# A change to a kernel

A Trainium2 kernel in raw Bass. Each change is traced through the code before it is run; then its result is given, and at the end why.

## The inputs

From the reference program:

~~~python
kernel_name = 'mk_xattn_ffn_d1_seqx_r8_7d4d0a'
~~~

The reference program's inputs, by name, type and shape:

~~~text
x: float32 [32, 128, 128]
ctx_1024: float32 [32, 128, 128]
L0_xattn_W_qkv: float32 [128, 3072]
L0_xattn_W_out: float32 [1024, 128]
L0_xattn_b_out: float32 [128]
L0_ffn_Wg: float32 [16, 128]
L0_ffn_bg: float32 [16]
L0_ffn_Wgu: float32 [16, 128, 256]
L0_ffn_bgu: float32 [16, 256]
L0_ffn_Wd: float32 [16, 128, 128]
L0_ffn_bd: float32 [16, 128]
~~~

## The kernel

This version passes the check below. Parts that the changes do not touch are left out, as marked.

~~~python
from contextlib import ExitStack
import concourse.bass as bass
from concourse import mybir
F32 = mybir.dt.float32
F16 = mybir.dt.float16
I32 = mybir.dt.int32
U32 = mybir.dt.uint32
ALU = mybir.AluOpType
ACT = mybir.ActivationFunctionType
AX = mybir.AxisListType
P = 128
HI, LO = 0, 1
TOP = 16.0
TINY = 1e-30
EPS = 1e-5
ALPHA = 1.702
LIMIT = 7.0
NOWHERE = 1 << 20
def xattn_moe_kernel(nc, x, ctx, W_qkv, W_out, b_out, Wg, bg, Wgu, bgu, Wd, bd, out):
    NB, S, D = x.shape
    INNER = W_out.shape[0]
    NE = Wg.shape[0]
    DH = 64
    NH = INNER // DH
    PAIRS = NB // 2
    QUADS = NH // 4
    STEPS = 2 * QUADS
    ALLQ = PAIRS * STEPS
    TOK = NB * S
    ROOM = TOK + P
    ROW = P + 2
    BLOCKS = 2 * TOK // P + NE
    BPAIRS = BLOCKS // 2
    NBUF = 12
    NZ = 6
    VW = DH + 2
    assert S == P and D == P and NE == 16 and STEPS == 8 and BLOCKS == 80
    places = nc.dram_tensor("places", [NE * ROOM + P, ROW], F32, kind="Internal").ap()
    results = nc.dram_tensor("results", [2 * TOK, D], F32, kind="Internal").ap()
    bias_gu_rows = nc.dram_tensor("bias_gu_rows", [2, 2, NE * P], F16, kind="Internal").ap()
    bias_d_rows = nc.dram_tensor("bias_d_rows", [2, NE * P], F16, kind="Internal").ap()
    es = ExitStack()
    with es:
        def sb(name, shape, dt=F32):
            return es.enter_context(nc.sbuf_tensor(name, shape, dt))
        def sem(name):
            return es.enter_context(nc.semaphore(name))
        banks = [es.enter_context(nc.psum_tensor(f"bank{i}", [P, 512], F32)) for i in range(8)]
        score_bank = banks[0:2]
        pt_bank, o_bank, qk_bank, misc_bank, ot_bank, out_bank = banks[2:8]
# ... lines 51 to 138 left out
        GROUPS = (BLOCKS + 2 + 5) // 6
# ... lines 140 to 147 left out
        factors stat stat_agg pool_add rstd_ok under_ok shift_ok xhat_ok ctx_ok x_bias prep_mm prep_hi
        qk_mm qk_copied first_high first_split qk_high act_high act_split qk_split v_mm v_hi misc_free
        score_mm qmax_ok nbias_ok exp_ok pt_mm pt_hi pt_lo pv_mm rsum_ok o_ok ot_mm ot_hi ot_lo out_mm
        x1_ok stat2 stat2_agg rstd2_ok under2_ok shift2_ok y_ok yhalf ylow yT_mm lg_mm rank_mm
        best_ok best_at_ok choice_ok onehot_ok chosen_ok egap_ok
        place_ok next_ok slots_ok denom_ok wgt_ok wgt2_ok row_ok
        table_cols table_mm table_ok cleared
        t_mm t_ok gu_mm gate_ok up_ok sig_ok glu_ok h_ok ht_mm ht_hi ht_lo d_mm z_ok
        sum_ok fin_ok fin_sent""".split()
        s = {n: sem("s_" + n) for n in names}
        block_in = [sem(f"s_block_in{i}") for i in range(NBUF)]
        scattered = [sem(f"s_scattered{i}") for i in range(2)]
        z_sent = [sem(f"s_z_sent{i}") for i in range(NZ)]
        in_w = [sem(f"s_in_w{i}") for i in range(3)]
        in_ctx = [sem(f"s_in_ctx{i}") for i in range(4)]
        in_x = [sem(f"s_in_x{i}") for i in range(2)]
        results_in = [sem(f"s_results_in{i}") for i in range(4)]
        def wait(eng, name, value):
            if not isinstance(value, int) or value > 0:
                eng.wait_ge(s[name], value)
        def wait_alone(eng, name, value):
            wait(eng, name, value)
            if not isinstance(value, int):
                eng.sem_inc(s["carrier"], 1)
        def live(p, r, lag):
            return not isinstance(p, int) or 0 <= p * STEPS + r - lag < ALLQ
        def pair_live(q):
            return not isinstance(q, int) or 0 <= q < PAIRS
        USES = {"YT": -2, "LG": -2, "V0": 1, "V1": 1, "RANK": -2, "PREP": 2, "V2": 1, "V3": 1}
        ORDER = list(USES)
        SPREADS = {(0, "LG"): (2, 1), (1, "RANK"): (3, 2), (PAIRS - 2, "PREP"): (5, 2)}
        def misc_before(p, item):
            if not isinstance(p, int):
                return p * len(ORDER) + (misc_before(2, item) - 2 * len(ORDER))
            before = [(pp, it) for pp in range(p) for it in ORDER]
            before += [(p, it) for it in ORDER[:ORDER.index(item)]]
            return 6 + sum(0 <= pp + USES[it] < PAIRS or (pp, it) in SPREADS for pp, it in before)
        FIRST, LAST = 2, PAIRS - 2
        DIRECT = (1, 4, 6)
        VIA = [t for t in range(8) if t not in DIRECT]
        def copied_before(q, t):
            return (q - 1) * len(VIA) + sum(k < t for k in VIA)
        def direct_before(q, t):
            return (q - 1) * len(DIRECT) + sum(k < t for k in DIRECT)
        def qk_item(par, t, half):
            which, blk = (t % 4) // 2, 4 * (t // 4) + 2 * (t % 2)
            return qk[:, par, which, half, blk:blk + 2, :]
        def over_pairs(eng, body):
            for p in range(PAIRS + 2):
                body(p, p % 2)
        STAGES = 5
        def block_live(q, lag):
            return not isinstance(q, int) or 0 <= q - lag < BPAIRS
        def over_blocks(eng, body):
            for q in range(NBUF):
                body(q, q, 0)
            with eng.Fori(1, BPAIRS // NBUF) as i:
                for u in range(NBUF):
                    body(i * NBUF + u, u, i)
            for q in range(BPAIRS // NBUF * NBUF, BPAIRS + STAGES):
                body(q, q % NBUF, q // NBUF)
        def wait_sent(eng, q, u, i, lag):
            if not isinstance(q, int) or q >= lag:
                eng.wait_ge(z_sent[(u - lag) % NZ], i * (NBUF // NZ * 32) + 32 * ((u - lag) // NZ + 1))
        halves = payload[:, :, :, :, 0:P].bitcast(F16)
        rows_in = stage[:, 0:NBUF * 2 * ROW].rearrange("p (b t w) -> p b t w", b=NBUF, t=2)
        rows16 = rows_in[:, :, :, 0:P].bitcast(F16)
        t_bank = [banks[0][:, :].bitcast(F16), banks[1][:, :].bitcast(F16)]
        gu_bank, ht_bank, d_bank, table_bank = banks[2:4], banks[4:6], banks[6:8], banks[7]
        r_in = ctx_sb[:, 0:NB, :].rearrange("p (u c b) d -> p u c b d", u=4, c=2)
        gu_stage = stage[:, :].rearrange("p (e f c) -> p c e f", e=NE, c=2)
        d_stage = stage[:, 0:NE * D].rearrange("p (e n) -> p e n", e=NE)
        def d_chunk(p, r):
            return 2 * (p - 2) + r // 4 if 2 <= p < 6 and r in (1, 5) else None
        def gu_chunk(p, r):
            return r if p == PAIRS - 1 else None
        block = es.enter_context(nc.Block())
        DEEP = 4
        CHUNK = DEEP * P
        CHUNKS = TOK // CHUNK
        sorted_rows = places[0:NE * ROOM, :].rearrange("(e r) w -> e r w", e=NE)
        @block.sync
        def _(sp):
            for c in range(3):
                third = slice(c * INNER, (c + 1) * INNER)
                sp.dma_start(stage[:, third], W_qkv[:, third]).then_inc(in_w[c], 16)
            sp.dma_start(x_sb[:, 0:4, :], x[0:4].rearrange("b t d -> t b d")).then_inc(in_x[0], 16)
            for c in range(4):
                sp.wait_ge(in_ctx[c], 16)
            by_head = W_out.rearrange("(h j i c d) n -> h c j i d n", h=2, j=2, i=2, c=2)
            for h in range(2):
                for c in range(2):
                    for i in range(2):
                        at = 3 * INNER + (2 * h + c) * 256
                        sp.dma_start(stage[64 * i:64 * i + 64, at:at + 256].rearrange("d (j n) -> d j n", j=2),
                                     by_head[h, c, :, i].rearrange("j d n -> d j n")).then_inc(s["in_wo"], 16)
            sp.dma_start(x_sb[:, 4:NB, :], x[4:NB].rearrange("b t d -> t b d")).then_inc(in_x[1], 16)
            sp.wait_ge(s["w_lo"], 3)
            sp.dma_start(stage[:, 0:NE * D].rearrange("f (e n) -> f e n", e=NE),
                         Wd.rearrange("e f n -> f e n")).then_inc(s["in_wd"], 16)
            sp.wait_ge(s["blank_ok"], 2)
            for c in range(CHUNKS):
                wait(sp, "cleared", 16 * c)
# ... lines 251 to 276 left out
            for par in range(2):
                sp.wait_ge(scattered[par], 64 * (PAIRS // 2))
            sp.wait_ge(s["cleared"], 16 * (CHUNKS + 1))
            sp.wait_ge(s["blank_in"], 16)
            sp.wait_ge(s["gu_lo"], 8)
            sp.wait_ge(s["table_ok"], 1)
            def load(q, u, i):
                if block_live(q, 0):
                    both = sp.value_load(block_starts[0:1, bass.ds(q, 1)], min_val=0, max_val=1024 * 1024 - 1)
                    wait_sent(sp, q, u, i, NBUF)
                    for t, at in enumerate((both % 1024, both // 1024)):
                        place = nc.s_assert_within(at, 0, NE * ROOM // P, skip_runtime_bounds_check_because="the table holds no other") * P
                        sp.dma_start(rows_in[:, u, t, :], places[bass.ds(place, P), :]).then_inc(block_in[u], 16)
            over_blocks(sp, load)
            for k in range(NZ):
                sp.wait_ge(z_sent[k], 32 * len(range(k, BPAIRS, NZ)))
            res = results.rearrange("(c b p) d -> c p b d", c=2, p=P)
            for g in range(NB // 4):
# ... lines 295 to 299 left out
        def _(act):
# ... lines 301 to 307 left out
            def scale_ctx(q):
                wait(act, "prep_mm", q)
                nc.scalar.activation(xhat[:, 1, :, :], ctx_sb[:, bass.ds(q * 2, 2), :], ACT.Copy,
                                     scale=scale_to[:, 1:2]).then_inc(s["ctx_ok"], 1)
            def normal_rows(q):
                wait(act, "prep_mm", q)
                wait(act, "shift_ok", q - 1)
                for j in range(2):
                    nc.scalar.activation(xhat[:, 0, j, :], x_sb[:, q * 2 + j, :], ACT.Identity, bias=shift[:, j:j + 1],
                                         scale=rstd[:, j:j + 1]).then_inc(s["xhat_ok"], 1)
            act.wait_ge(s["scales"], 1)
            scale_ctx(0)
            for c in range(3):
                third = slice(c * INNER, (c + 1) * INNER)
                nc.scalar.activation(w_qkv[:, HI, third], stage[:, third], ACT.Copy, scale=scale_to[:, 0:1]).then_inc(s["w_hi"], 1)
                if c == 0:
                    act.wait_ge(s["prep_mm"], 1)
                    nc.scalar.activation(xT[:, 0, HI, :], misc_bank[:, :], ACT.Copy).then_inc(s["prep_hi"], 1)
                    scale_ctx(1)
            def copy_qk(q, par, t):
                wait(act, "qk_mm", q * 8 + t + 1)
                if t in DIRECT:
                    wait(act, "score_mm", q * 8 - 8)
                    nc.scalar.activation(qk_item(par, t, HI).rearrange("p i n -> p (i n)"), qk_bank[:, :],
                                         ACT.Copy).then_inc(s["act_high"], 1)
                else:
                    k = copied_before(q, t)
                    wait(act, "qk_split", k - 1)
                    nc.scalar.activation(qkf[:, k % 2, :], qk_bank[:, :], ACT.Copy).then_inc(s["qk_copied"], 1)
            def v_high(q, par, k, bank=misc_bank):
                wait(act, "v_mm", q * 4 + k + 1)
                wait(act, "pv_mm", q * 8 - 12 + 4 * (k // 2))
                nc.scalar.activation(v[:, par, HI, k // 2, 8 * (k % 2):8 * (k % 2) + 8, 0:DH],
                                     bank[:, :].rearrange("p (h d) -> p h d", h=8), ACT.Copy).then_inc(s["v_hi"], 1)
# ... lines 342 to 371 left out
            def steps(p, par):
                for r in range(STEPS):
# ... lines 374 to 414 left out
                    if ORDER[r] == "PREP" and pair_live(p + 2):
                        wait(act, "prep_mm", p + 3)
                        nc.scalar.activation(xT[:, par, HI, :], misc_bank[:, :], ACT.Copy).then_inc(s["prep_hi"], 1)
                    if ORDER[r] == "YT" and pair_live(p - 2):
                        wait(act, "yT_mm", p - 1)
                        nc.scalar.activation(yT[:, :], misc_bank[:, 0:256], ACT.Copy).then_inc(s["misc_free"], 1)
                    if isinstance(p, int):
                        weights_high(p, r)
# ... lines 423 to 449 left out
        def _(pool):
# ... lines 451 to 464 left out
            def inverse_root(ready, count, mean_var, ve, rs, done, adds):
                wait_alone(pool, ready, count)
                nc.gpsimd.tensor_scalar(ve[:, :], mean_var[:, :, 1], EPS, None, ALU.add).then_inc(s["pool_add"], 1)
                wait(pool, "pool_add", adds)
                nc.gpsimd.tensor_tensor(rs[:, :], ve[:, :], minus_half[:, :], ALU.pow).then_inc(s[done], 1)
            def row_shift(q):
                nc.gpsimd.tensor_tensor(under[:, :], zeros[:, 0:2], mv[:, :, 0], ALU.subtract).then_inc(s["under_ok"], 1)
                wait(pool, "rstd_ok", q + 1)
                wait(pool, "under_ok", q - 1)
                nc.gpsimd.tensor_tensor(shift[:, :], under[:, :], rstd[:, :], ALU.mult).then_inc(s["shift_ok"], 1)
            def row_shift2(q):
                nc.gpsimd.tensor_tensor(under2[:, :], zeros[:, 0:2], mv2[:, :, 0], ALU.subtract).then_inc(s["under2_ok"], 1)
                wait(pool, "rstd2_ok", q + 1)
                wait(pool, "under2_ok", q + 1)
                nc.gpsimd.tensor_tensor(shift2[:, :], under2[:, :], rstd2[:, :], ALU.mult).then_inc(s["shift2_ok"], 1)
            def add_b_out(q):
                wait(pool, "xhat_ok", q * 2 + 2)
                for j in range(2):
                    nc.gpsimd.tensor_tensor(x_sb[:, q * 2 + j, :], x_sb[:, q * 2 + j, :], bout_bc[:, :],
                                            ALU.add).then_inc(s["x_bias"], 1)
# ... lines 485 to 494 left out
            def split_qk(q, par, t):
                k = copied_before(q, t)
                each = qkf[:, k % 2, :].rearrange("p (i n) -> p i n", i=2)
                wait(pool, "qk_copied", k + 1)
                if t == 0:
                    wait(pool, "score_mm", q * 8 - 8)
                nc.gpsimd.tensor_tensor(qk_item(par, t, HI), each, zeros[:, :].rearrange("p (i n) -> p i n", i=2),
                                        ALU.add).then_inc(s["qk_high"], 1)
                wait(pool, "qk_high", k + 1)
                nc.gpsimd.tensor_tensor(qk_item(par, t, LO), each, qk_item(par, t, HI), ALU.subtract).then_inc(s["qk_split"], 1)
# ... lines 505 to 510 left out
            def denominators(q):
                wait(pool, "egap_ok", q * 2 + 2)
                nc.gpsimd.tensor_scalar(denom[:, :], egap[:, :], 1.0, None, ALU.add).then_inc(s["denom_ok"], 1)
            def finish_rows(q):
                wait(pool, "wgt_ok", q + 1)
                nc.gpsimd.tensor_tensor(payload[:, q % 2, :, 1, P], payload[:, q % 2, :, 0, P], egap[:, :],
                                        ALU.mult).then_inc(s["wgt2_ok"], 1)
                nc.gpsimd.tensor_copy(payload[:, q % 2, :, :, P + 1].bitcast(I32),
                                      row_no[:, q * 2:q * 2 + 2, :]).then_inc(s["row_ok"], 1)
            def scatter(q, rows):
                wait(pool, "slots_ok", q + 1)
                wait(pool, "wgt2_ok", q + 1)
                wait(pool, "row_ok", q + 1)
                wait(pool, "cleared", 16 * (q // 2 + 1))
                wait(pool, "ylow", q * 2 + 2)
                for j in rows:
                    for c in range(2):
                        nc.gpsimd.indirect_dma_start(
                            out=places, out_offset=bass.IndirectOffsetOnAxis(ap=slots[:, q % 2, 2 * j + c:2 * j + c + 1], axis=0),
                            in_=payload[:, q % 2, j, c, :], in_offset=None).then_inc(scattered[q % 2], 16)
            def adds_before(p):
                if isinstance(p, int):
                    return 2 + sum((pp + 2 < PAIRS) + (0 <= pp - 1 < PAIRS) for pp in range(p))
                return p * 2 + (adds_before(2) - 4)
            def steps(p, par):
                adds = adds_before(p)
                for r in range(STEPS):
# ... lines 538 to 551 left out
                    if r == 7 and pair_live(p - 1):
                        for j in range(2):
                            wait(pool, "yhalf", p * 2 - 1 + j)
                            nc.gpsimd.tensor_tensor(halves[:, 1 - par, j, :, P:2 * P], y[:, j, :].unsqueeze(1).to_broadcast([P, 2, P]),
                                                    halves[:, 1 - par, j, :, 0:P], ALU.subtract).then_inc(s["ylow"], 1)
                    if r == (3 if p >= PAIRS else 6) and pair_live(p - 2):
                        denominators(p - 2)
                    if r == 4 and p >= PAIRS:
                        finish_rows(p - 2)
                    if (p, r) == (PAIRS + 1, 5):
                        scatter(p - 2, (0, 1))
                    if (p, r) == (PAIRS, 6):
                        scatter(p - 2, (1,))
                    if p <= PAIRS and pair_live(p - 3):
                        if r == 0:
                            finish_rows(p - 3)
# ... lines 568 to 570 left out
            def send(q, u, i):
                if block_live(q, 5):
                    for t in range(2):
                        wait_alone(pool, "z_ok", q * 2 - 9 + t)
                        to = rows_in[:, (u + NBUF - 5) % NBUF, t, P + 1:ROW].bitcast(U32)
                        nc.gpsimd.indirect_dma_start(
                            out=results, out_offset=bass.IndirectOffsetOnAxis(ap=to, axis=0),
                            in_=z[:, (u - 5) % NZ, t, :], in_offset=None,
                            bounds_check=2 * TOK - 1, oob_is_err=False).then_inc(z_sent[(u - 5) % NZ], 16)
            over_blocks(pool, send)
        @block.vector
        def _(dve):
            count = [0]
            def link(ins):
                count[0] += 1
                ins.then_inc(s["setup"], 1)
                dve.wait_ge(s["setup"], count[0])
            def magnitude(col, ap):
                nc.vector.tensor_reduce(largest[:, col:col + 1], ap, AX.X, ALU.max,
                                        apply_absolute_value=True).then_inc(s["absmax"], 1)
            parts = [0]
            def part_magnitude(ap):
                nc.vector.tensor_reduce(part_largest[:, parts[0]:parts[0] + 1], ap, AX.X, ALU.max,
                                        apply_absolute_value=True).then_inc(s["part_max"], 1)
                parts[0] += 1
            spreads = [0]
            def row_maxima(bank, n):
                spreads[0] += 1
                dve.wait_ge(s["largest_mm"], spreads[0])
                nc.vector.tensor_reduce(row_max[0:n, :], bank[0:n, 0:P], AX.X, ALU.max).then_inc(s["row_max_ok"], 1)
                dve.wait_ge(s["row_max_ok"], spreads[0])
                nc.vector.tensor_scalar(diag[0:n, 0:n], ident[0:n, 0:n], row_max[0:n, 0:1], None, ALU.mult).then_inc(s["diag_ok"], 1)
                dve.wait_ge(s["spread_mm"], spreads[0])
            def make_scales(a, b, name):
                link(nc.vector.tensor_scalar(top[:, a:b], top[:, a:b], TINY, 1.0 / TOP, ALU.max, ALU.mult))
                link(nc.vector.tensor_copy(scale_from[:, a:b], top[:, a:b]))
                nc.vector.reciprocal(scale_to[:, a:b], scale_from[:, a:b]).then_inc(s[name], 1)
            def prep_stats(q):
                wait_alone(dve, "xhat_ok", q * 2)
                for j in range(2):
                    nc.vector.bn_stats(stats[:, j, :], x_sb[:, q * 2 + j, :]).then_inc(s["stat"], 1)
                for j in range(2):
                    wait_alone(dve, "stat", q * 2 + j + 1)
                    nc.vector.bn_aggr(mv[:, j, :], stats[:, j, :]).then_inc(s["stat_agg"], 1)
            def prep_rows(q):
                wait(dve, "rstd_ok", q + 1)
                wait(dve, "prep_mm", q)
                for j in range(2):
                    nc.vector.tensor_scalar(xhat[:, 0, j, :], x_sb[:, q * 2 + j, :], mv[:, j, 0:1], rstd[:, j:j + 1],
                                            ALU.subtract, ALU.mult).then_inc(s["xhat_ok"], 1)
            def prep_low(q, par, bank=misc_bank):
                wait(dve, "prep_hi", q + 1)
                nc.vector.tensor_tensor(xT[:, par, LO, :], bank[:, :], xT[:, par, HI, :], ALU.subtract).then_inc(s["misc_free"], 1)
            def v_low(q, par, k, bank=misc_bank):
                wait(dve, "v_hi", q * 4 + k + 1)
                heads = slice(8 * (k % 2), 8 * (k % 2) + 8)
                nc.vector.tensor_tensor(v[:, par, LO, k // 2, heads, 0:DH], bank[:, :].rearrange("p (h d) -> p h d", h=8),
                                        v[:, par, HI, k // 2, heads, 0:DH], ALU.subtract).then_inc(s["misc_free"], 1)
            for c in range(3):
                dve.wait_ge(in_w[c], 16)
# ... lines 631 to 645 left out
            def qkv_low(c):
                third = slice(c * INNER, (c + 1) * INNER)
                dve.wait_ge(s["w_hi"], c + 1)
                nc.vector.scalar_tensor_tensor(out=w_qkv[:, LO, third], in0=stage[:, third], scalar=scale_to[:, 0:1],
                                               in1=w_qkv[:, HI, third], op0=ALU.mult, op1=ALU.subtract).then_inc(s["w_lo"], 1)
            def first_low(t):
                dve.wait_ge(s["first_high"], t + 1)
                nc.vector.tensor_tensor(qk_item(0, t, LO), first_bank[t % 2][:, :].rearrange("p (i n) -> p i n", i=2),
                                        qk_item(0, t, HI), ALU.subtract).then_inc(s["first_split"], 1)
            qkv_low(0)
            prep_low(0, 0)
            qkv_low(1)
            first_low(0)
            qkv_low(2)
            first_low(1)
            prep_stats(1)
            first_low(2)
            first_low(3)
            prep_rows(1)
            link(nc.vector.tensor_tensor(fac[:, 1:2], scale_from[:, 0:1], scale_from[:, 1:2], ALU.mult))
            for t in range(4, 8):
                first_low(t)
                if t == 4:
                    link(nc.vector.tensor_tensor(fac[:, 4:5], fac[:, 1:2], scale_from[:, 0:1], ALU.mult))
                    link(nc.vector.tensor_scalar(fac[:, 0:1], fac[:, 4:5], DH ** -0.5, None, ALU.mult))
                    nc.vector.tensor_scalar(fac[:, 2:3], fac[:, 4:5], -DH ** -0.5, None, ALU.mult).then_inc(s["factors"], 1)
                v_low(0, 0, t - 4, first_v_bank[t % 2])
                if t == 5:
                    prep_low(1, 1, ot_bank)
            def largest_of(p, item):
                first, n = SPREADS[p, item]
                row_maxima(misc_bank, n)
                nc.vector.tensor_reduce(top[:, first:first + 1], misc_bank[:, P:P + n], AX.X, ALU.max).then_inc(s["misc_free"], 1)
                dve.wait_ge(s["misc_free"], misc_before(p, item) + 1)
            def with_bias(p, item):
                a = SPREADS[p, item][0]
                largest_of(p, item)
                make_scales(a, a + 1, "scales2")
                dve.wait_ge(s["scales2"], 1 if a == 3 else 2)
            def split(hi, lo, src, scale):
                link(nc.vector.tensor_scalar(hi, src, scale, None, ALU.mult))
                nc.vector.scalar_tensor_tensor(out=lo, in0=src, scalar=scale, in1=hi,
                                               op0=ALU.mult, op1=ALU.subtract).then_inc(s["bias_half"], 1)
            dve.wait_ge(s["in_small"], 16 * 5)
            b_up = bgu_sb[:, :].rearrange("p (f c) -> p f c", c=2)[:, :, 1]
            link(nc.vector.tensor_scalar(b_up, b_up, 1.0, None, ALU.add))
            dve.wait_ge(s["wgT_mm"], 1)
            nc.vector.tensor_copy(wg_T[:, :], out_bank[:, 0:NE]).then_inc(s["wgT_ok"], 1)
            def first_weights(q):
                wait(dve, "denom_ok", q + 1)
                nc.vector.reciprocal(payload[:, q % 2, :, 0, P], denom[:, :]).then_inc(s["wgt_ok"], 1)
            def weight_scales(p, r):
                if (p, r) == (0, ORDER.index("LG")):
                    largest_of(0, "LG")
                    make_scales(2, 3, "scales")
                    dve.wait_ge(s["scales"], 2)
                    link(nc.vector.tensor_tensor(fac[:, 3:4], fac[:, 1:2], scale_from[:, 2:3], ALU.mult))
                if (p, r) == (1, ORDER.index("RANK")):
                    with_bias(1, "RANK")
                    split(bd_half[:, HI, :], bd_half[:, LO, :], bd_sb[:, :], scale_to[:, 3:4])
                if (p, r) == (LAST, ORDER.index("PREP")):
                    with_bias(LAST, "PREP")
                    for c in range(2):
                        split(bgu_half[:, HI, c, :], bgu_half[:, LO, c, :],
                              bgu_sb[:, :].rearrange("p (f c) -> p c f", c=2)[:, c], scale_to[:, 5:6])
            def weights_low(p, r):
                if (p, r) == (0, 0):
                    dve.wait_ge(s["in_wo"], 16 * 8)
                    magnitude(2, stage[:, 3 * INNER:4096])
                if (p, r) == (0, 2):
                    dve.wait_ge(s["wo_hi"], 1)
                    nc.vector.scalar_tensor_tensor(out=w_out[:, LO].rearrange("p b n -> p (b n)"), in0=stage[:, 3 * INNER:4096],
                                                   scalar=scale_to[:, 2:3], in1=w_out[:, HI].rearrange("p b n -> p (b n)"),
                                                   op0=ALU.mult, op1=ALU.subtract).then_inc(s["wo_lo"], 1)
                if p == 0 and r >= 4:
                    dve.wait_ge(s["in_wd"], 16)
                    part_magnitude(stage[:, (r - 4) * 512:(r - 3) * 512])
                if (p, r) == (1, 0):
                    dve.wait_ge(s["part_max"], 11)
                    magnitude(3, part_largest[:, 7:11])
                    magnitude(4, bd_sb[:, :])
                k = d_chunk(p, r)
                if k is not None:
                    two = slice(2 * k, 2 * k + 2)
                    dve.wait_ge(s["d_hi"], k + 1)
                    nc.vector.scalar_tensor_tensor(out=w_d[:, LO, two], in0=d_stage[:, two], scalar=scale_to[:, 3:4], in1=w_d[:, HI, two],
                                                   op0=ALU.mult, op1=ALU.subtract).then_inc(s["d_lo"], 1)
                if 7 <= p < 11 and r in (1, 5):
                    dve.wait_ge(s["in_wgu"], 16)
# ... lines 735 to 739 left out
                    magnitude(6, bgu_sb[:, :])
                k = gu_chunk(p, r)
                if k is not None:
                    e4, half = slice(4 * (k % 4), 4 * (k % 4) + 4), k // 4
                    dve.wait_ge(s["gu_hi"], k + 1)
                    nc.vector.scalar_tensor_tensor(out=w_gu[:, LO, e4, half * P:(half + 1) * P], in0=gu_stage[:, half, e4],
                                                   scalar=scale_to[:, 5:6], in1=w_gu[:, HI, e4, half * P:(half + 1) * P],
                                                   op0=ALU.mult, op1=ALU.subtract).then_inc(s["gu_lo"], 1)
            def steps(p, par):
                for r in range(STEPS):
                    n = p * STEPS + r
                    if live(p, r, 6):
                        wait(dve, "ot_hi", n - 5)
                        nc.vector.tensor_tensor(oT[:, r % 2, LO, :], ot_bank[:, 0:256], oT[:, r % 2, HI, :],
                                                ALU.subtract).then_inc(s["ot_lo"], 1)
                    if live(p, r, 0):
                        wait(dve, "score_mm", n + 1)
                        nc.vector.tensor_reduce(qmax[:, r % 2, :], score_bank[r % 2][:, :].rearrange("p (h k) -> p h k", h=4),
                                                AX.X, ALU.max).then_inc(s["qmax_ok"], 1)
                    if r in (2, 6) and pair_live(p - 1):
                        j = r // 4
                        wait(dve, "out_mm", p * 8 - 4 + 4 * j)
                        wait(dve, "x_bias", p * 2)
                        row = x_sb[:, p * 2 - 2 + j, :]
                        nc.vector.scalar_tensor_tensor(out=row, in0=out_bank[:, 0:P], scalar=fac[:, 3:4], in1=row,
                                                       op0=ALU.mult, op1=ALU.add).then_inc(s["x1_ok"], 1)
                    if r == 2 and pair_live(p - 2):
                        wait_alone(dve, "misc_free", misc_before(p, "V0"))
                        wait(dve, "egap_ok", p * 2 - 4)
                        for j in range(2):
                            nc.vector.max(best[:, j, :], logits[:, j, :]).then_inc(s["best_ok"], 1)
                    if r == 6 and pair_live(p - 1):
                        for j in range(2):
                            wait_alone(dve, "x1_ok", p * 2 - 1 + j)
                            nc.vector.bn_stats(stats2[:, j, :], x_sb[:, p * 2 - 2 + j, :]).then_inc(s["stat2"], 1)
                    if live(p, r, 2):
                        wait(dve, "pt_hi", n - 1)
                        nc.vector.tensor_tensor(pT[:, r % 2, LO, :], pt_bank[:, :], pT[:, r % 2, HI, :],
                                                ALU.subtract).then_inc(s["pt_lo"], 1)
                    weight_scales(p, r)
                    if live(p, r, 3):
                        wait(dve, "pv_mm", n - 2)
                        nc.vector.reciprocal(rsum[:, :], o_bank[:, 0:4 * (DH + 1)].rearrange("p (h w) -> p h w", h=4)[:, :, DH]).then_inc(s["rsum_ok"], 1)
                    if pair_live(p + 1) and r in DIRECT:
                        wait(dve, "act_high", direct_before(p + 1, r) + 1)
                        nc.vector.tensor_tensor(qk_item(1 - par, r, LO), qk_bank[:, :].rearrange("p (i n) -> p i n", i=2),
                                                qk_item(1 - par, r, HI), ALU.subtract).then_inc(s["act_split"], 1)
                    if ORDER[r][0] == "V" and pair_live(p + 1):
                        v_low(p + 1, 1 - par, int(ORDER[r][1]))
                    if r == 0 and pair_live(p + 2):
                        if isinstance(p, int) and p == 0:
                            dve.wait_ge(in_x[1], 16)
                        prep_stats(p + 2)
                    if r == 2 and pair_live(p - 2):
                        for j in range(2):
                            wait_alone(dve, "best_ok", p * 2 - 3 + j)
                            nc.vector.max_index(best_at[:, j, :], best[:, j, :], logits[:, j, :]).then_inc(s["best_at_ok"], 1)
                    if r == 3 and pair_live(p - 2):
                        wait(dve, "best_at_ok", p * 2 - 2)
                        wait(dve, "misc_free", misc_before(p, "RANK"))
                        nc.vector.tensor_copy(choice[:, :].rearrange("p (j k) -> p j k", j=2), best_at[:, :, 0:2]).then_inc(s["choice_ok"], 1)
                        wait(dve, "choice_ok", p - 1)
# ... lines 802 to 807 left out
                    if live(p, r, 3):
                        wait(dve, "rsum_ok", n - 2)
                        wait(dve, "ot_mm", n - 6)
                        nc.vector.tensor_tensor(o_nat[:, (r - 3) % 4, :].rearrange("p (h d) -> p h d", h=4),
                                                o_bank[:, 0:4 * (DH + 1)].rearrange("p (h w) -> p h w", h=4)[:, :, 0:DH],
                                                rsum[:, :].unsqueeze(2).to_broadcast([P, 4, DH]), ALU.mult).then_inc(s["o_ok"], 1)
                    if r == 4 and p >= PAIRS:
                        first_weights(p - 2)
                    if ORDER[r] == "RANK" and pair_live(p - 2):
                        wait(dve, "rank_mm", p - 1)
                        now = next_place[:, par, :]
                        nc.vector.tensor_tensor(place_all, misc_bank[:, 0:2 * NE].rearrange("p (j e) -> p j e", j=2),
                                                now.unsqueeze(1).to_broadcast([P, 2, NE]), ALU.add).then_inc(s["place_ok"], 1)
                        nc.vector.tensor_tensor(next_place[:, 1 - par, :], misc_bank[:, 2 * NE:3 * NE], now, ALU.add).then_inc(s["next_ok"], 1)
                        wait(dve, "place_ok", p - 1)
                        nc.vector.tensor_tensor(picked[:, :, :].rearrange("p (j k) e -> p j k e", j=2),
                                                onehot[:, :, :].rearrange("p (j k) e -> p j k e", j=2),
                                                place_all.unsqueeze(2).to_broadcast([P, 2, 2, NE]), ALU.mult).then_inc(s["misc_free"], 1)
                    if r == 3 and pair_live(p - 2):
                        wait(dve, "onehot_ok", p - 1)
# ... lines 828 to 830 left out
                    if r == 5 and pair_live(p - 2):
                        wait(dve, "misc_free", misc_before(p, "RANK") + 1)
                        with nc.allow_low_precision(reason="one whole number and zeros, exact"):
                            nc.vector.tensor_reduce(slots[:, par, :], picked[:, :, :], AX.X, ALU.add).then_inc(s["slots_ok"], 1)
                    if r == 7 and pair_live(p - 1):
                        if not isinstance(p, int) or p > 2:
                            dve.wait_ge(scattered[1 - par], (p - 2 + par) * 32)
                        for j in range(2):
                            wait(dve, "y_ok", p * 2 - 1 + j)
                            nc.vector.tensor_copy(halves[:, 1 - par, j, :, 0:P], y[:, j, :].unsqueeze(1).to_broadcast([P, 2, P])).then_inc(s["yhalf"], 1)
                    if r == 7 and p < PAIRS and pair_live(p - 2):
                        first_weights(p - 2)
                    if ORDER[r] == "PREP" and pair_live(p + 2):
                        prep_low(p + 2, par)
                    if ORDER[r] == "LG" and pair_live(p - 2):
                        wait(dve, "lg_mm", p - 1)
                        nc.vector.tensor_tensor(logits[:, :, :], misc_bank[:, 0:2 * NE].rearrange("p (j e) -> p j e", j=2),
                                                bg_bc[:, :].unsqueeze(1).to_broadcast([P, 2, NE]), ALU.add).then_inc(s["misc_free"], 1)
                    if isinstance(p, int):
                        weights_low(p, r)
            over_pairs(dve, steps)
            final = next_place[:, PAIRS % 2, :]
            dve.wait_ge(s["misc_free"], misc_before(PAIRS + 2, "V0"))
            counts, blocks, upto, passed, mine, first = (blocks_f[:, k, :] for k in range(6))
            link(nc.vector.scalar_tensor_tensor(out=counts, in0=expert_no[:, :], scalar=-float(ROOM), in1=final, op0=ALU.mult, op1=ALU.add))
            link(nc.vector.tensor_scalar(blocks_i[:, :], counts, float(P - 1), None, ALU.add))
            link(nc.vector.tensor_scalar(blocks_i[:, :], blocks_i[:, :], 7, None, ALU.logical_shift_right))
            link(nc.vector.tensor_copy(blocks, blocks_i[:, :]))
            link(nc.vector.memset(first, 1.0))
            link(nc.vector.tensor_tensor_scan(upto, first, blocks, 0.0, ALU.mult, ALU.add))
            link(nc.vector.tensor_scalar(passed, upto, part_no[:, 0:1], None, ALU.is_le))
            link(nc.vector.tensor_tensor(mine, passed, blocks, ALU.mult))
            link(nc.vector.tensor_reduce(table_f[:, 0:1], passed, AX.X, ALU.add))
            link(nc.vector.tensor_reduce(table_f[:, 2:3], mine, AX.X, ALU.add))
            link(nc.vector.tensor_tensor(table_f[:, 3:4], part_no[:, :], table_f[:, 2:3], ALU.subtract))
            link(nc.vector.scalar_tensor_tensor(out=table_f[:, 1:2], in0=table_f[:, 0:1], scalar=float(ROOM // P), in1=table_f[:, 3:4],
                                                op0=ALU.mult, op1=ALU.add))
            link(nc.vector.tensor_scalar(table_f[:, 1:2], table_f[:, 1:2], float(NE * ROOM // P), None, ALU.min))
            nc.vector.tensor_scalar(table_f[:, 0:1], table_f[:, 0:1], float(NE - 1), None, ALU.min).then_inc(s["table_cols"], 1)
            dve.wait_ge(s["table_mm"], 1)
            starts = table_bank[0:1, P:2 * P].rearrange("o (b t) -> o b t", t=2)
# ... lines 872 to 912 left out
        def _(pe):
            def three(dst, a_hi, a_lo, b_hi, b_lo, start=True, stop=True):
                nc.tensor.matmul(dst, a_hi, b_hi, start=start, stop=False)
                nc.tensor.matmul(dst, a_hi, b_lo, start=False, stop=False)
                return nc.tensor.matmul(dst, a_lo, b_hi, start=False, stop=stop)
            def prep(q, bank=misc_bank):
                wait(pe, "xhat_ok", q * 2 + 2)
                wait(pe, "ctx_ok", q + 1)
                for w in range(2):
                    for j in range(2):
                        last = nc.tensor.transpose(bank[:, (2 * w + j) * P:(2 * w + j + 1) * P], xhat[:, w, j, :], ident[:, :])
                last.then_inc(s["prep_mm"], 1)
            def project_qk(q, par, t, bank=qk_bank):
                which, blk = (t % 4) // 2, 4 * (t // 4) + 2 * (t % 2)
                src = slice(which * 256, which * 256 + 256)
                if q == 0:
                    wait(pe, "first_split", t - 1)
                elif q == 1 and t == 0:
                    wait(pe, "first_split", 8)
                elif (t - 1) % 8 in DIRECT:
                    wait(pe, "act_split", direct_before(q, t))
                else:
                    wait(pe, "qk_copied", copied_before(q, t))
                for i in range(2):
                    col = which * INNER + (blk + i) * P
                    last = three(bank[:, i * 256:i * 256 + 256], w_qkv[:, HI, col:col + P], w_qkv[:, LO, col:col + P],
                                 xT[:, par, HI, src], xT[:, par, LO, src])
                last.then_inc(s["qk_mm"], 1)
            def project_v(par, k, bank=misc_bank):
                tok = slice(256 + (k // 2) * P, 256 + (k // 2) * P + P)
                cols = slice(2 * INNER + (k % 2) * 512, 2 * INNER + (k % 2) * 512 + 512)
                three(bank[:, :], xT[:, par, HI, tok], xT[:, par, LO, tok], w_qkv[:, HI, cols], w_qkv[:, LO, cols]
                      ).then_inc(s["v_mm"], 1)
            spreads = [0]
            def spread(bank, first, n):
                spreads[0] += 1
                pe.wait_ge(s["absmax"], first + n)
                nc.tensor.transpose(bank[0:n, 0:P], largest[:, first:first + n], ident[:, :]).then_inc(s["largest_mm"], 1)
                pe.wait_ge(s["diag_ok"], spreads[0])
                nc.tensor.matmul(bank[:, P:P + n], ones2[0:n, :], diag[0:n, 0:n], start=True, stop=True).then_inc(s["spread_mm"], 1)
            pe.wait_ge(s["consts"], 7)
            spread(score_bank[0], 0, 2)
            pe.wait_ge(s["in_small"], 16 * 5)
            nc.tensor.transpose(out_bank[:, 0:NE], wg_nat[:, :], ident[0:NE, 0:NE]).then_inc(s["wgT_mm"], 1)
            prep(0)
            wait(pe, "misc_free", 1)
            for t in range(8):
                pe.wait_ge(s["w_lo"], min(t // 2 + 1, 3))
                project_qk(0, 0, t, first_bank[t % 2])
                if t >= 4:
                    wait(pe, "misc_free", max(t - 4, 1))
                    project_v(0, t - 4, first_v_bank[t % 2])
                if t == 5:
                    prep(1, ot_bank)
            pe.wait_ge(s["ones_v"], 2)
            def scores(par, r, n):
                j, half, odd = r // 4, (r // 2) % 2, r % 2
                rows, tok = slice(64 * odd, 64 * odd + 64), slice(j * P, j * P + P)
                wait(pe, "exp_ok", n - 1)
                for k in range(4):
                    a = [qk[rows, par, 0, h, 4 * half + k, tok] for h in range(2)]
                    b = [qk[rows, par, 1, h, 4 * half + k, tok] for h in range(2)]
                    last = three(score_bank[r % 2][:, k * P:(k + 1) * P], a[HI], a[LO], b[HI], b[LO])
                last.then_inc(s["score_mm"], 1)
            def steps(p, par):
                for r in range(STEPS):
                    if isinstance(p, int) and (p, r) == (1, 0):
                        pe.wait_ge(s["wgT_ok"], 1)
                    n = p * STEPS + r
                    if live(p, r, 0):
                        if r in (0, 2):
                            if p == 0:
                                wait(pe, "first_split", 4 + 2 * r)
                            else:
                                wait(pe, "qk_split", copied_before(p, 4 + 2 * r))
                                wait(pe, "act_split", direct_before(p, 4 + 2 * r))
                        scores(par, r, n)
                    if live(p, r, 2):
                        wait(pe, "exp_ok", n - 1)
                        wait(pe, "pt_lo", n - 2)
                        for k in range(4):
                            last = nc.tensor.transpose(pt_bank[:, k * P:(k + 1) * P], probs[:, r % 2, k, :], ident[:, :])
                        last.then_inc(s["pt_mm"], 1)
                    if pair_live(p + 1):
                        project_qk(p + 1, 1 - par, r)
                    item = ORDER[r]
                    if isinstance(p, int) and (p, item) in SPREADS:
                        wait(pe, "misc_free", misc_before(p, item))
                        spread(misc_bank, *SPREADS[p, item])
                    elif pair_live(p + USES[item]):
                        wait(pe, "misc_free", misc_before(p, item))
                        if item[0] == "V":
                            project_v(1 - par, int(item[1]))
                        elif item == "PREP":
                            prep(p + 2)
                        elif item == "RANK":
                            wait(pe, "chosen_ok", p - 1)
                            c0, c1 = chosen16[:, 0, :], chosen16[:, 1, :]
                            nc.tensor.matmul(misc_bank[:, 0:NE], before16[:, :], c0, start=True, stop=True)
                            for at, first in ((NE, before16), (2 * NE, ones16)):
                                nc.tensor.matmul(misc_bank[:, at:at + NE], first[:, :], c1, start=True, stop=False)
                                last = nc.tensor.matmul(misc_bank[:, at:at + NE], ones16[:, :], c0, start=False, stop=True)
                            last.then_inc(s["rank_mm"], 1)
                        elif item == "YT":
                            wait(pe, "y_ok", p * 2 - 2)
                            for j in range(2):
                                last = nc.tensor.transpose(misc_bank[:, j * P:(j + 1) * P], y[:, j, :], ident[:, :])
                            last.then_inc(s["yT_mm"], 1)
                        else:
                            for j in range(2):
                                last = nc.tensor.matmul(misc_bank[:, j * NE:(j + 1) * NE], yT[:, j * P:(j + 1) * P], wg_T[:, :],
                                                        start=True, stop=True)
                            last.then_inc(s["lg_mm"], 1)
                    if live(p, r, 3):
                        vp = par if r >= 3 else 1 - par
                        rr = (r - 3) % STEPS
                        j, half, odd = rr // 4, (rr // 2) % 2, rr % 2
                        wait(pe, "pt_lo", n - 2)
                        wait(pe, "o_ok", n - 3)
                        if r == 3 and isinstance(p, int) and p < 2:
                            wait(pe, "misc_free", 6 if p == 0 else misc_before(0, "V3") + 1)
                        for k in range(4):
                            head, tok = 8 * half + 2 * k + odd, slice(k * P, k * P + P)
# ... lines 1036 to 1044 left out
                    if live(p, r, 6):
                        wait(pe, "ot_lo", n - 5)
                        if isinstance(p, int) and (p, r) == (0, 6):
                            pe.wait_ge(s["wo_lo"], 1)
                        if r % 4 == 2:
# ... lines 1050 to 1060 left out
            def fill(bank, n):
                for k in range(n):
                    nc.tensor.matmul(bank[:, :], ones16[:, :], w_qkv[:, HI, 0:512], start=True, stop=True)
# ... lines 1064 to 1067 left out
            def plus_bias(dst, a_hi, a_lo, b_hi, b_lo, bias):
                nc.tensor.matmul(dst, ones16[:, :], bias, start=True, stop=False)
                return three(dst, a_hi, a_lo, b_hi, b_lo, start=False)
            known = {}
            def load_experts(v, i):
                g = (v + 1) // 3
                if g not in known:
                    six = pe.value_load(expert_groups[0:1, bass.ds(i * (NBUF // 3) + g, 1)], min_val=0, max_val=NE ** 6 - 1)
                    known[g] = [six // NE ** k % NE for k in range(6)]
            def experts_of(v):
                g, at = (v + 1) // 3, 2 * ((v + 1) % 3)
                return known[g][at:at + 2]
            def expert_steps(q, u, i):
                if u == 0:
# ... lines 1082 to 1084 left out
                if block_live(q, 0):
# ... lines 1086 to 1091 left out
                    last.then_inc(s["t_mm"], 1)
                    if isinstance(q, int) and q < 4:
                        fill(ht_bank[0], (14, 2, 2, 2)[q])
                if block_live(q, 1):
# ... lines 1096 to 1123 left out
_INS = ["x", "ctx_1024", "L0_xattn_W_qkv", "L0_xattn_W_out", "L0_xattn_b_out", "L0_ffn_Wg", "L0_ffn_bg",
        "L0_ffn_Wgu", "L0_ffn_bgu", "L0_ffn_Wd", "L0_ffn_bd"]
def kernel(**inputs):
# ... lines 1127 to 1132 left out
    for name in _INS:
        a = _np.ascontiguousarray(inputs[name])
        arrays[f"in_{name}_dram"] = a
        args.append(nc.dram_tensor(f"in_{name}_dram", a.shape, _mybir.dt.from_np(a.dtype), kind="ExternalInput").ap())
    shape = inputs["x"].shape
    args.append(nc.dram_tensor("out_0_dram", shape, _mybir.dt.float32, kind="ExternalOutput").ap())
# ... lines 1139 to 1142 left out
~~~

## The check

Each version is built for the chip and then run in the instruction-level simulator with its race detector on. The run must end, and the outputs must be finite and agree with the reference within bounds. A version can fail by a data race, a semaphore race, a deadlock, NaN or inf, wrong values, a read of memory that it has not written, or a refusal by the build. The simulator fills memory that was never written with NaN and refuses most reads of bytes that still belong to an earlier tile. The race detector takes semaphore waits and drains, with what follows from them, as order. Queue order serves between TensorE's matmuls and transposes, except in the row-tile case below; on another engine it does not order a compute instruction's write after an earlier compute instruction's read, whatever the distance. It also counts as data races, when nothing orders them, two engines on one PSUM bank and 32-partition quadrant, reads included; two matmuls from different row tiles of one tiling mode into one bank and quadrant; and two Pool instructions in which different Q7 cores both read or both write the same 16 partitions, the cores being counted from each operand's start partition. A wait on an engine's compute instruction covers its earlier compute instructions. Most reads of SBUF or PSUM bytes last written under another tensor's name are refused, padding included.

## Change 1, to the kernel above

~~~diff
--- before.py
+++ after.py
@@ -175,14 +175,19 @@
             return not isinstance(q, int) or 0 <= q < PAIRS
         USES = {"YT": -2, "LG": -2, "V0": 1, "V1": 1, "RANK": -2, "PREP": 2, "V2": 1, "V3": 1}
         ORDER = list(USES)
-        SPREADS = {(0, "LG"): (2, 1), (1, "RANK"): (3, 2), (PAIRS - 2, "PREP"): (5, 2)}
+        SPREADS = {(0, "LG"): (2, 1), (1, "RANK"): (3, 2)}
+        BESIDE = {(11, "V0"): (5, 2)}
         def misc_before(p, item):
+            if isinstance(p, int):
+                beside = sum((pp, ORDER.index(it)) <= (p, ORDER.index(item)) for pp, it in BESIDE)
+                return items_before(p, item) + beside
+            return items_before(p, item)
+        def items_before(p, item):
             if not isinstance(p, int):
-                return p * len(ORDER) + (misc_before(2, item) - 2 * len(ORDER))
+                return p * len(ORDER) + (items_before(2, item) - 2 * len(ORDER))
             before = [(pp, it) for pp in range(p) for it in ORDER]
             before += [(p, it) for it in ORDER[:ORDER.index(item)]]
             return 6 + sum(0 <= pp + USES[it] < PAIRS or (pp, it) in SPREADS for pp, it in before)
-        FIRST, LAST = 2, PAIRS - 2
         DIRECT = (1, 4, 6)
         VIA = [t for t in range(8) if t not in DIRECT]
         def copied_before(q, t):
@@ -220,7 +225,7 @@
         def d_chunk(p, r):
             return 2 * (p - 2) + r // 4 if 2 <= p < 6 and r in (1, 5) else None
         def gu_chunk(p, r):
-            return r if p == PAIRS - 1 else None
+            return 2 * (p - 12) + r // 4 if 12 <= p < 16 and r in (1, 5) else None
         block = es.enter_context(nc.Block())
         DEEP = 4
         CHUNK = DEEP * P
@@ -673,12 +678,12 @@
                 if t == 5:
                     prep_low(1, 1, ot_bank)
             def largest_of(p, item):
-                first, n = SPREADS[p, item]
+                first, n = BESIDE[p, item] if (p, item) in BESIDE else SPREADS[p, item]
                 row_maxima(misc_bank, n)
                 nc.vector.tensor_reduce(top[:, first:first + 1], misc_bank[:, P:P + n], AX.X, ALU.max).then_inc(s["misc_free"], 1)
-                dve.wait_ge(s["misc_free"], misc_before(p, item) + 1)
+                dve.wait_ge(s["misc_free"], misc_before(p, item) + ((p, item) in SPREADS))
             def with_bias(p, item):
-                a = SPREADS[p, item][0]
+                a = 5 if (p, item) in BESIDE else 3
                 largest_of(p, item)
                 make_scales(a, a + 1, "scales2")
                 dve.wait_ge(s["scales2"], 1 if a == 3 else 2)
@@ -703,8 +708,8 @@
                 if (p, r) == (1, ORDER.index("RANK")):
                     with_bias(1, "RANK")
                     split(bd_half[:, HI, :], bd_half[:, LO, :], bd_sb[:, :], scale_to[:, 3:4])
-                if (p, r) == (LAST, ORDER.index("PREP")):
-                    with_bias(LAST, "PREP")
+                if (p, ORDER[r]) in BESIDE:
+                    with_bias(p, ORDER[r])
                     for c in range(2):
                         split(bgu_half[:, HI, c, :], bgu_half[:, LO, c, :],
                               bgu_sb[:, :].rearrange("p (f c) -> p c f", c=2)[:, c], scale_to[:, 5:6])
@@ -764,7 +769,7 @@
                         nc.vector.scalar_tensor_tensor(out=row, in0=out_bank[:, 0:P], scalar=fac[:, 3:4], in1=row,
                                                        op0=ALU.mult, op1=ALU.add).then_inc(s["x1_ok"], 1)
                     if r == 2 and pair_live(p - 2):
-                        wait_alone(dve, "misc_free", misc_before(p, "V0"))
+                        wait_alone(dve, "misc_free", misc_before(p, "LG") + 1)
                         wait(dve, "egap_ok", p * 2 - 4)
                         for j in range(2):
                             nc.vector.max(best[:, j, :], logits[:, j, :]).then_inc(s["best_ok"], 1)
@@ -996,6 +1001,9 @@
                     if pair_live(p + 1):
                         project_qk(p + 1, 1 - par, r)
                     item = ORDER[r]
+                    if (p, item) in BESIDE:
+                        wait(pe, "misc_free", misc_before(p, item) - 1)
+                        spread(misc_bank, *BESIDE[p, item])
                     if isinstance(p, int) and (p, item) in SPREADS:
                         wait(pe, "misc_free", misc_before(p, item))
                         spread(misc_bank, *SPREADS[p, item])
~~~

### Trace

1. The hunks in order.
 - Hunk 1: `SPREADS` loses (14, "PREP"). `BESIDE = {(11, "V0"): (5, 2)}` is new. `misc_before` becomes `items_before` plus a beside term, touching every wait on `misc_free` that uses `misc_before`. `FIRST, LAST` go.
 - Hunk 2: `gu_chunk` moves from p = 15, r = 0..7 to p = 12..15, r in (1, 5). It touches `w_gu`, `stage`, `gu_hi`, `gu_lo`.
 - Hunk 3: `largest_of` and `with_bias` look up `BESIDE`, and the final `misc_free` wait changes.
 - Hunk 4: `weight_scales` runs the gate/up bias split at (11, V0).
 - Hunk 5: the Vector wait before `nc.vector.max` becomes `misc_before(p, "LG") + 1`.
 - Hunk 6: TensorE runs `spread(misc_bank, 5, 2)` before the normal V0 item of p = 11.

2. Constants. BLOCKS = 80 = 2·TOK/128 + 16 gives TOK = 4096, NB = 32, PAIRS = 16. `over_pairs` is unrolled, p = 0..17, so every p is an int and only the int branches run. `items_before` is defined after `misc_before` in the same scope and before any call, so the name resolves.

3. Counts of `misc_free`. The base is 6. p = 0 has LG (spread), V0, V1, PREP, V2, V3: 6 items. p = 1 has V0, V1, RANK (spread), PREP, V2, V3: 6. p = 2..10 have 8 each: 72. So `items_before(11, "YT")` = 96, because 6 + 12 + 72 is 90.

4. Correction to step 3: the sum is 90. Then LG = 91, `items_before(11, "V0")` = 92 and `misc_before(11, "V0")` = 93. V1 is 94, RANK 95, PREP 96. Old total at (18, V0): 90 + 24 + 8 + 3 + 3 + 3 = 131. New: p = 14 has 7 items, giving 130, plus 1 beside = 131. The final Vector wait is met by exactly the same number of increments.

5. TensorE at (11, r = 2). `wait(pe, "misc_free", misc_before(p, item) - 1)` waits for 92: YT freed by ScalarE (91), LG freed by the logits add on VectorE at r = 1 (92). The bank is then free. `spread` writes the transpose into rows 0:2 and, after `diag_ok`, the columns 128:130. Since (11, "V0") is not in `SPREADS`, the `elif` runs: wait for 93, then `project_v`. The value 93 is the increment of `largest_of`'s reduce. The V0 matmuls cannot overwrite what that reduce still reads.

6. VectorE at (11, r = 2). `weight_scales` stands before `v_low`, so the spread's increment is 93 and V0's is 94. `largest_of` waits for `misc_before(11, "V0") + False` = 93, its own reduce. For (0, "LG") and (1, "RANK") the `+ True` keeps the old numbers. Then V1 on TensorE waits for 94, reached by `v_low` of V0. At r = 3 the choice copy waits for 95, reached by `v_low` of V1 earlier in that step. At r = 5 the slots reduce waits for 95 + 1 = 96, reached by `picked` at r = 4.

7. Would the `max` at r = 2 have waited for an increment issued later on its own queue? With the old expression, yes: `misc_before(11, "V0")` is now 93. The changed line gives `misc_before(11, "LG") + 1` = 92, the logits add at r = 1. For p = 2..10 it equals the old value, since LG is live wherever `pair_live(p - 2)` holds. For p = 12..17 both terms include the beside one. The RAW on `logits` stays covered.

8. Can different increments meet one `misc_free` wait? ScalarE increments only for YT among these, and each item's write waits for all earlier frees. The spread adds one more link to that chain: 92, spread, 93, V0, 94. No two increments from different engines are open together.

9. The spread's handshake. TensorE counts spreads as start, (0, LG), (1, RANK), (11, V0): the fourth. `row_maxima` is also at its fourth use where the old one at 14 was. `largest_mm`, `diag_ok` and `spread_mm` waits agree. VectorE reads `misc_bank` only after `largest_mm`. The second matmul writes only after `diag_ok`, which follows the wait on `row_max_ok`; the reduce reads after `spread_mm`. The skill page on PSUM asks for guarding by bank and quadrant, and these waits never leave two engines in the bank together.

10. Row tiles: the `ones2[0:n, :]` matmul has K = 2, while `project_v` has K = 128. Do they overlap in the bank? Waits for `diag_ok` before and `misc_free` 93 after separate them.

11. Deadlock question. TensorE stops in `spread` until VectorE reaches `weight_scales(11, 2)`. VectorE first needs: `ot_hi` n-5; `score_mm` 91 (n = 90), issued earlier in this TensorE step; `out_mm` 84, for items up to 83, whose lag-6 step is n = 89; `x_bias` 22; `misc_free` 92; `egap_ok` 18; `pt_hi` 89, whose `pt_mm` is issued before the spread. None needs TensorE work after the spread. ScalarE must do `pt_hi` before it waits for V0's `v_mm`; its step (lines 374 to 414) is left out. VectorE's printed order has `pt_lo` before `v_low`, and the visible tail of ScalarE's step ends with PREP and YT copies, consistent with `v_high` late.

12. `pe.wait_ge(s["absmax"], first + n)` asks for 7, hence `magnitude(6, ...)`. The parts run over `7 <= p < 11`, the last at (10, 5). The condition before `magnitude(6, bgu_sb[:, :])` is in lines 735 to 739, left out. It must fall no later than the end of (11, 1). It cannot name `LAST`, which is gone and whose lines are untouched; the analogous block for column 3 stands at r = 0 of the next pair.

13. `with_bias(11, "V0")`: a = 5, the make_scales increment brings `scales2` to 2, and the wait is 2. `link` counts in program order on VectorE alone, so moving it renumbers consistently. The two `split` calls read `bgu_sb`, whose +1 was linked earlier, and `scale_to[:, 5:6]` after the wait. Operands and dtypes are unchanged.

14. `gu_chunk`: p = 12 gives k = 0, 1; p = 13 gives 2, 3; p = 15 gives 6, 7. All 8 are covered once in rising order, so `gu_hi` k + 1 and the later `gu_lo` 8 hold. VectorE waits for `gu_hi` at the step's end, as ScalarE's `weights_high` is also at its end; nothing in that ScalarE step needs VectorE work after that point. The scales are ready at (11, 2), before (12, 1). ScalarE's own wait for `scales2` is in the left-out `weights_high`.

15. `stage` holds Wgu until SP has passed `sp.wait_ge(s["gu_lo"], 8)`, so finishing chunks over four pairs does not meet the row loads. Does writing `w_gu` from p = 12 meet a live buffer? Its allocation is left out. `w_qkv` stays readable under its own name in `fill` after the pair phase, so `w_gu` is not laid over those bytes.

16. Weighing. All printed counts agree and no wait precedes its increment. The riskiest new access is the spread's transpose into `misc_bank` at (11, V0), followed by V0's matmuls. It is closed by the wait for 92 before it and by `wait(pe, "misc_free", misc_before(p, item))` = 93 after it. What remains is in unseen lines: the place of `magnitude(6)` and the order inside ScalarE's step, either of which would show as a hang. The forecast is a pass.

Verdict before the run: it passes the check (chance of passing: 84 in 100).

### Result

The version passed the check.

## Why change 1 passed

A near version deadlocked:

~~~text
DeadlockException: Deadlock detected!
simulate(): machine quiescent with 19 timeline(s) still parked — deadlock:
  Core 0: PE waits for DVE, DVE waits for ACT, ACT waits for PE.
  The program has branches, so an instruction said to be still to come may never run.
  Core 0: PE is stuck at I-13789 (Matmult, kernel.py:957): s_diag_ok (Sem114) is 3 and must be >= 4. DVE I-7440 (TensorScalarPtr, kernel.py:607) would add 1, but comes 5 instructions after I-7432, where DVE is stuck.
  Core 0: DVE is stuck at I-7432 (EventSemaphore, just before kernel.py:775): s_misc_f
~~~

From that version to this one:

~~~diff
--- before.py
+++ after.py
@@ -770,5 +770,5 @@
                                                        op0=ALU.mult, op1=ALU.add).then_inc(s["x1_ok"], 1)
                     if r == 2 and pair_live(p - 2):
-                        wait_alone(dve, "misc_free", misc_before(p, "V0"))
+                        wait_alone(dve, "misc_free", misc_before(p, "LG") + 1)
                         wait(dve, "egap_ok", p * 2 - 4)
                         for j in range(2):
~~~

The risk lies at p = 11, r = 2. The new `BESIDE` spread adds one `misc_free` increment between LG's and V0's. From the code: 90 before YT, 91 after it, 92 after LG, 93 after the spread, 94 after V0. So `misc_before(11, "V0")` is now 93.

VectorE issues `nc.vector.max` before `weight_scales(p, r)`, and `largest_of` there gives increment 93. The changed line, `wait_alone(dve, "misc_free", misc_before(p, "LG") + 1)`, asks only for 92, which the logits add gave at r = 1. That is all `max` needs of `misc_free`, since it reads `logits`.

The near version kept `misc_before(p, "V0")` and so waited for 93 ahead of its own producer. The message shows this. DVE is parked at I-7432, the wait just before kernel.py:775, on `s_misc_f` (cut off there; the value 93 comes from the code). The TensorScalarPtr I-7440, likely `row_maxima`'s `diag` product, comes 5 instructions later. PE stands in the spread's matmul with `s_diag_ok` at 3, needing 4. The message has DVE waiting for ACT and ACT waiting for PE. In the printed code ACT adds to `misc_free` only for YT, next at p = 12, and the increment that should bring 93 is VectorE's own.

The deciding rule comes from the code, and the message agrees with it: an in-order queue cannot wait for an increment that a later instruction on that queue must give. In the kernel before the change no spread stood between LG and V0, so the old expression was 92.

The trace in hindsight. The forecast was right. Step 7 decided it: it asked whether `max` would wait for an increment issued later on its own queue, and found 93 under the old expression against 92 under the new.

Step 3 is false at "`items_before(11, "YT")` = 96": the value is 6 + 12 + 72 = 90, as step 4 corrects. The other printed counts recompute, including 131 in total, the fourth spread and `scales2` at 2.

Step 11 rested on ScalarE's left-out lines, step 12 on the unseen condition before `magnitude(6, ...)`, step 14 on `weights_high`, and step 15 on an unprinted allocation. The pass settles these for the simulator only; a chip run was not run.

To carry over. When an extra increment is inserted into a counted semaphore chain, recompute every wait that uses the shared count function, and check that none now asks for the new increment ahead of the instruction on its own queue that gives it.
